# A change to a kernel

A Trainium2 kernel in raw Bass. Each change is traced through the code before it is run; then its result is given, and at the end why.

## The inputs

From the reference program:

~~~python
kernel_name = 'mk_macaron_d2_jaxref_r8_e0b0c8'
~~~

The reference program's inputs, by name, type and shape:

~~~text
L0_attn_x: float32 [4, 512, 128]
L0_attn_wq: float32 [128, 128]
L0_attn_wk: float32 [128, 128]
L0_attn_wv: float32 [128, 128]
L0_attn_out_w: float32 [128, 128]
L0_attn_out_b: float32 [128]
L0_ffn_q_node_w: float32 [15, 128]
L0_ffn_q_node_b: float32 [15]
L0_ffn_q_w1: float32 [16, 128, 64]
L0_ffn_q_b1: float32 [16, 64]
L0_ffn_q_w2: float32 [16, 64, 128]
L0_ffn_q_b2: float32 [16, 128]
L0_ffn_k_node_w: float32 [15, 128]
L0_ffn_k_node_b: float32 [15]
L0_ffn_k_w1: float32 [16, 128, 64]
L0_ffn_k_b1: float32 [16, 64]
L0_ffn_k_w2: float32 [16, 64, 128]
L0_ffn_k_b2: float32 [16, 128]
L0_ffn_v_node_w: float32 [15, 128]
L0_ffn_v_node_b: float32 [15]
L0_ffn_v_w1: float32 [16, 128, 64]
L0_ffn_v_b1: float32 [16, 64]
L0_ffn_v_w2: float32 [16, 64, 128]
L0_ffn_v_b2: float32 [16, 128]
L1_attn_norm_w: float32 [128]
L1_attn_W_in: float32 [128, 512]
L1_attn_conv_w: float32 [256, 4]
L1_attn_conv_b: float32 [256]
L1_attn_W_x: float32 [256, 96]
L1_attn_W_dt: float32 [64, 256]
L1_attn_b_dt: float32 [256]
L1_attn_A_log: float32 [256, 16]
L1_attn_D: float32 [256]
L1_attn_W_out: float32 [256, 128]
L1_ffn_gate_w: float32 [8, 128]
L1_ffn_gate_bias: float32 [8]
L1_ffn_w1: float32 [8, 256, 128]
L1_ffn_w2: float32 [8, 128, 256]
L1_ffn_w3: float32 [8, 256, 128]
L1_ffn_sw1: float32 [256, 128]
L1_ffn_sw2: float32 [128, 256]
L1_ffn_sw3: float32 [256, 128]
~~~

## The kernel

This version passes the check below. Parts that the changes do not touch are left out, as marked.

~~~python
from contextlib import ExitStack
import numpy as np
import concourse.bass as bass
from concourse import mybir
F32 = mybir.dt.float32
F32R = mybir.dt.float32r
BF16 = mybir.dt.bfloat16
ALU = mybir.AluOpType
ACT = mybir.ActivationFunctionType
AX_X = mybir.AxisListType.X
P = 128
T = 512
NT = T // P
BATCHES = 4
PAIRS = BATCHES // 2
LEAVES, LEAF_W, TREES = 16, 64, 3
M1 = LEAVES * LEAF_W // P
STEPS = TREES * M1
EXPERTS, MLPS = 8, 9
MSTEPS = MLPS * 2
HEADS, DH, SLOTS = 16, 8, 6
NSTATE, NHALF = 16, 2
EPS = 1e-5
LEAF_SCALE = float(np.float32(1.0) / np.sqrt(P).astype(np.float32))
HEAD_SCALE = float(1.0 / np.sqrt(np.float32(DH)))
LAYERS = ["ffn", "mha", "ffn", "moe", "mamba", "moe"]
UNITS = [(kind, batch) for kind in LAYERS for batch in range(2)]
# ... lines 28 to 38 stand in the diff
        self.sem, self.kind, self.per, self.step = sem, kind, per, step
        self.made = 0
    def by(self, instruction):
        self.made += 1
        instruction.then_inc(self.sem, self.step)
    def at(self, k, i):
        assert 0 <= i < self.per and 0 <= k < COUNT[self.kind]
        return (k * self.per + i + 1) * self.step
    def whole(self):
        assert self.made == self.per * COUNT[self.kind], (self.made, self.per, self.kind)
def program(nc, A, out):
    with ExitStack() as ctx:
        def sb(name, shape, dt=F32, stack=ctx):
            return stack.enter_context(nc.sbuf_tensor(name, shape, dt))
        def sem(name):
            return ctx.enter_context(nc.semaphore(name))
        bank = ctx.enter_context(nc.psum_tensor("bank", [P, 8, T], F32))
        fw1 = [sb(f"fw1_{s}", [P, TREES, M1 * P], F32R) for s in "hl"]
        fw2 = [sb(f"fw2_{s}", [P, TREES, M1, P], F32R) for s in "hl"]
        mw = [sb(f"mw_{s}", [P, MLPS, 6, P], F32R) for s in "hl"]
        aw = [sb(f"aw_{s}", [P, 5, P], F32R) for s in "hl"]
        win = [sb(f"win_{s}", [P, 4, P], F32R) for s in "hl"]
        rw = [sb(f"rw_{s}", [P, 96 + EXPERTS], F32R) for s in "hl"]
        biasw = sb("biasw", [P, TREES * (M1 * P + P)], BF16)
        b1w = biasw[:, 0:TREES * M1 * P].rearrange("p (t n) -> p t n", t=TREES)
        b2w = biasw[:, TREES * M1 * P:].rearrange("p (t n) -> p t n", t=TREES)
        owT = sb("owT", [P, P])
        out_b = sb("out_b", [P, P])
        half = sb("half", [P, NT, EXPERTS])
        euler = sb("euler", [P, NT, EXPERTS])
        wx = sb("wx", [P, NHALF, 160])
        wdt = sb("wdt", [64, NHALF, P])
        wout = sb("wout", [P, NHALF, P])
        col = sb("col", [P, 20])
# ... lines 73 to 75 left out
        amat = sb("amat", [P, NHALF, NSTATE])
        gate_b = sb("gate_b", [P, EXPERTS])
        tri = sb("tri", [P, EXPERTS, EXPERTS])
        ident = sb("ident", [P, P])
        cbf = sb("cbf", [P, 3, P], BF16)
        identb, mask_qk, mask_kq = cbf[:, 0, :], cbf[:, 1, :], cbf[:, 2, :]
        tree = sb("tree", [96, TREES, P], BF16)
        pick = sb("pick", [96, 32], BF16)
        X = sb("X", [P, 2, NT, P])
        xn = sb("xn", [P, 2, NT, P])
        xT = [sb(f"xT_{s}", [P, 2, T], F32R) for s in "hl"]
        R = sb("R", [P, 2, TREES, T], BF16)
        xm = [R[:, p, 0:2, :].rearrange("p a t -> p (a t)").bitcast(F32).rearrange("p (t d) -> p t d", t=NT)
              for p in range(2)]
        cmp = [R[:, p, 1:3, :].rearrange("p a t -> p (a t)").bitcast(F32)
               .rearrange("p (c t a b) -> p c t a b", c=2, t=NT, a=EXPERTS) for p in range(2)]
        dbit = sb("dbit", [96, T], BF16)
        st = sb("st", [P, NT, 6])
        mv = sb("mv", [P, NT, 2])
        small = sb("small", [P, 8, NT])
        lnv, y0, ve, y2, rstd, gmax, gsum, grec = (small[:, i, :] for i in range(8))
# ... lines 97 to 113 stand in the diff
        f_k = [sb(f"f_k{c}", [P, T], F32R, s) for c in "hl"]
        f_vT = sb("f_vT", [P, T], F32, s)
# ... lines 116 to 128 left out
        a_q = sb("a_q", [P, HEADS // 2, T], BF16, s)
        a_k = sb("a_k", [P, HEADS, T], BF16, s)
# ... lines 131 to 141 left out
        a_parts = [a_p[:, 2 + side].rearrange("p a t -> p (a t)").bitcast(BF16)[:, 0:3 * T]
# ... lines 143 to 151 left out
        n_db = sb("n_db", [P, NHALF, T], F32, s)
        n_h = sb("n_h", [P, NHALF, T], F32, s)
        n_hc = sb("n_hc", [P, NHALF, T], F32, s)
        n_cs = sb("n_cs", [P, 2, T], F32, s)
        n_bc = sb("n_bc", [96, T], BF16, s)
        n_r = sb("n_r", [96, T], F32, s)
# ... lines 158 to 175 stand in the diff
        dve_step = sem("dve_step")
# ... lines 177 to 186 left out
        t_cnt = sig("t_cnt", "ffn", TREES)
# ... lines 188 to 194 stand in the diff
        f_s1 = sig("f_s1", "ffn", STEPS)
# ... lines 196 to 220 left out
        NS1, NS2 = len(SLOT1), 4 * NT * 2
        a_proj = sig("a_proj", "mha", 5)
        a_rotd = sig("a_rotd", "mha", 2)
        a_prt = sig("a_prt", "mha", 6)
# ... lines 225 to 232 stand in the diff
        a_m1 = sig("a_m1", "mha", 2 * NS1)
        a_mpt = sig("a_mpt", "mha", 2)
# ... lines 235 to 251 left out
        n_sil = sig("n_sil", "mamba", 4)
        n_xdb = sig("n_xdb", "mamba", 2)
# ... lines 254 to 270 left out
        n_scan = sig("n_scan", "mamba", 2 * NSTATE)
        n_hcs = sig("n_hcs", "mamba", 2 * NSTATE)
# ... lines 273 to 280 stand in the diff
            eng.drain().then_inc(unit_done, 1)
            if u < NU - 1:
# ... lines 283 to 306 stand in the diff
                        .then_inc(x_in, 16)
                for u, (kind, p) in enumerate(UNITS):
                    k = kth[u]
                    if kind == "mha":
                        sp.wait_ge(unit_done, 4 * u)
                        a_rld.by(sp.dma_start(rope[:], A["rope"]))
                        for odd in range(2):
# ... lines 314 to 336 stand in the diff
                            sp.wait_ge(a_mwr.sem, a_mwr.at(k, part))
                            for odd in range(2):
# ... lines 339 to 341 left out
                sp.wait_ge(unit_done, 4 * NU)
                for p in range(2):
                    sp.dma_start(out[bass.ds(j * 2 + p, 1)].rearrange("o t p d -> p (o t) d"), X[:, p]).then_inc(x_out, 16)
# ... lines 345 to 351 stand in the diff
            pool.memset(euler[:], float(np.exp(np.float32(1.0))))
            pool.memset(cparts[:], 0.0).then_inc(setup_done, 1)
            pool.wait_ge(setup_done, 3)
            def prologue(u, stage):
                if u == NU:
                    return
                kind, p = UNITS[u]
                k = kth[u]
                if stage == "guess":
                    pool.wait_ge(g_var.sem, g_var.at(u, 0))
                    g_rsq.by(nc.gpsimd.tensor_tensor(y0, ve, half[:, :, 0], ALU.pow))
# ... lines 363 to 371 stand in the diff
                for u, (kind, p) in enumerate(UNITS):
# ... lines 373 to 383 left out
                    if kind == "mha":
                        a_fill.by(nc.gpsimd.memset(a_v[:, :, :, DH:32], 1.0))
                        for odd in (1, 0):
                            pool.wait_ge(a_fill.sem, a_fill.at(k, 1 - odd))
# ... lines 388 to 392 left out
                    if kind == "mamba":
# ... lines 394 to 398 left out
                        for n in range(2 * NSTATE):
# ... lines 400 to 406 left out
                            if m == 1 and n // 2 in POOL_STAGES:
                                prologue(u + 1, POOL_STAGES[n // 2])
# ... lines 409 to 423 stand in the diff
                    return
                kind, p = UNITS[u]
                k = kth[u]
                if stage == "high":
                    act.wait_ge(g_tr.sem, g_tr.at(u, 0))
                    g_xh.by(act.activation(xT[0][:, p, :], bank[:, 7, :], ACT.Copy,
                                           scale=norm_w if kind == "mamba" else 1.0))
            def ffn(j, u, k):
                for i in range(STEPS + 1):
# ... lines 433 to 439 left out
                    if i in (11, 19):
                        t = (11, 19).index(i)
                        act.wait_ge(f_s2.sem, f_s2.at(k, M1 * t + M1 - 1))
# ... lines 443 to 480 left out
            def mha(j, u, k):
                for side in range(2):
                    for c in range(3):
                        if c == 0:
                            act.wait_ge(a_rotd.sem, a_rotd.at(k, side))
# ... lines 486 to 495 stand in the diff
                    act.wait_ge(a_s2.sem, a_s2.at(k, s_))
                    if s_ >= 4:
                        act.wait_ge(a_pv.sem, a_pv.at(k, (s_ - 4) // 2))
# ... lines 499 to 507 left out
            def max_rows(k, part):
                act.wait_ge(a_mtr.sem, a_mtr.at(k, part))
# ... lines 510 to 515 left out
            def mamba(j, u, k):
# ... lines 517 to 519 left out
                for m in range(2):
                    act.wait_ge(n_in.sem, n_in.at(k, 2 + m))
                    n_sil.by(act.activation(n_sz[:, m, :], bank[:, 2 + m, :], ACT.Silu))
# ... lines 523 to 528 stand in the diff
                n_bc1.by(act.activation(n_bc[:], bank[0:96, 5, :], ACT.Copy))
# ... lines 530 to 537 left out
                for n in range(NSTATE):
# ... lines 539 to 543 left out
                    if n >= 2:
                        act.wait_ge(n_hcs.sem, n_hcs.at(k, 2 * n - 3))
# ... lines 546 to 554 stand in the diff
                for u, (kind, p) in enumerate(UNITS):
                    {"ffn": ffn, "moe": moe, "mha": mha, "mamba": mamba}[kind](j, u, kth[u])
                    unit_end(act, j, u)
# ... lines 558 to 580 stand in the diff
            def step(j, ins):
                steps[0] += 1
                ins.then_inc(dve_step, 1)
                dve.wait_ge(dve_step, steps[0])
            def newton(j):
                step(j, V.tensor_tensor(y2, y0, y0, ALU.mult))
                step(j, V.tensor_tensor(y2, y2, ve, ALU.mult))
                step(j, V.tensor_scalar(y2, y2, -0.5, 1.5, ALU.mult, ALU.add))
# ... lines 589 to 595 stand in the diff
                kind, p = UNITS[u]
                k = kth[u]
                if stage == "stats":
# ... lines 599 to 606 stand in the diff
                    dve.wait_ge(g_rsq.sem, g_rsq.at(u, 0))
                    newton(j)
# ... lines 609 to 620 stand in the diff
                    else:
                        g_xn.by(ins)
                if stage == "rms" and kind == "mamba":
                    dve.wait_ge(r_rsq.sem, r_rsq.at(k, 0))
                    dve.wait_ge(r_var.sem, r_var.at(k, 0))
# ... lines 626 to 633 stand in the diff
                    g_xl.by(V.scalar_tensor_tensor(xT[1][:, p, :], bank[:, 7, :], norm_w if kind == "mamba" else 1.0,
                                                   xT[0][:, p, :].bitcast(F32), ALU.mult, ALU.subtract))
# ... lines 636 to 643 left out
                if kind == "moe":
                    if stage == "first":
                        dve.wait_ge(e_log.sem, e_log.at(k, 0))
# ... lines 647 to 673 stand in the diff
                step(j, V.tensor_copy(cparts[:, :, 32:40], gr1))
                step(j, V.tensor_tensor(gr2, gr1, cparts[:, :, 32:40], ALU.subtract))
                e_prt.by(V.tensor_copy(cparts[:, :, 64:72], gr2))
            def add_rows(j, p, src, scale=1.0):
                V.scalar_tensor_tensor(flat(X[:, p]), src, scale, flat(X[:, p]), ALU.mult, ALU.add)
# ... lines 679 to 725 left out
            def mha(j, u, k, p):
                V.tensor_tensor(X[:, p], X[:, p], out_b[:].unsqueeze(1).to_broadcast([P, NT, P]), ALU.add)
                dve.wait_ge(a_rld.sem, a_rld.at(k, 0))
                for side in range(2):
                    s_ = HEAD_SCALE if side == 0 else 1.0
                    for c in range(2):
                        dve.wait_ge(a_proj.sem, a_proj.at(k, 2 * side + c))
# ... lines 733 to 757 left out
            def residual(k, side, c):
                dve.wait_ge(a_prt.sem, a_prt.at(k, 3 * side + c))
                a_res.by(V.tensor_tensor(a_rot[side][0], a_rot[side][0], a_parts[side][:, c, :], ALU.subtract))
            def maxima(k, which):
                for s_ in which:
                    part, (qt, h0, nh) = s_ // NS1, SLOT1[s_ % NS1]
                    w = (qt + 1) * P
                    dve.wait_ge(a_s1.sem, a_s1.at(k, s_))
                    src = bank[:, 4 + s_ % 2, 0:nh * w].rearrange("p (h w) -> p h w", w=w)
                    a_m1.by(V.tensor_reduce(a_mx[:, part, qt, h0:h0 + nh], src, AX_X, ALU.max, negate=True))
            def max_parts(j, k, part):
                dve.wait_ge(a_m1.sem, a_m1.at(k, part * NS1 + NS1 - 1))
# ... lines 770 to 774 left out
            def mamba(j, u, k, p):
# ... lines 776 to 798 left out
                dve.wait_ge(n_sil.sem, n_sil.at(k, 3))
# ... lines 800 to 809 left out
                dve.wait_ge(n_sil.sem, n_sil.at(k, 3))
                n_dtxs.by(V.tensor_tensor(n_dtx[:], n_dt[:], n_xc[:], ALU.mult))
                dve.wait_ge(n_dtxs.sem, n_dtxs.at(k, 0))
                for n in range(NSTATE):
# ... lines 814 to 819 left out
                    for m in range(NHALF):
# ... lines 821 to 823 left out
                        if n >= 1:
                            dve.wait_ge(n_hcs.sem, n_hcs.at(k, i - 2))
                        n_scan.by(V.tensor_tensor_scan(n_h[:, m, :], n_da[:, m, :], n_db[:, m, :], 0.0,
# ... lines 827 to 840 stand in the diff
                    prologue(j, 0, stage)
                for u, (kind, p) in enumerate(UNITS):
# ... lines 843 to 845 left out
        def _(pe):
            mm = nc.tensor.matmul
            pe.wait_ge(setup_done, 3)
# ... lines 849 to 854 left out
            def rows(dst, src, idn):
# ... lines 856 to 858 left out
            def back(b, src):
                return rows(lambda t: bank[:, b, t * P:(t + 1) * P], lambda t: src[:, t * P:(t + 1) * P], ident[:])
            def prologue(j, u, stage):
                if u == NU:
                    return
                kind, p = UNITS[u]
                k = kth[u]
                if stage == "turn":
                    pe.wait_ge(g_xn.sem, g_xn.at(u, 0))
                    src = xm[p] if kind == "mamba" else xn[:, p]
                    g_tr.by(rows(lambda t: bank[:, 7, t * P:(t + 1) * P], lambda t: src[:, t, :], ident[:]))
                if kind == "ffn":
                    if stage == "first":
                        pe.wait_ge(g_xl.sem, g_xl.at(u, 0))
                        t_sc.by(product(bank[0:96, 7, :], [rw[0][:, 0:96], rw[1][:, 0:96]], xs(p)))
                    if stage == "second":
                        pe.wait_ge(t_bit.sem, t_bit.at(k, 0))
                        t_cnt.by(mm(bank[:, 7, :], tree[:, 0, :], dbit[:], start=True, stop=True))
                    if stage in ("third", "fourth"):
                        t = ("third", "fourth").index(stage) + 1
                        pe.wait_ge(t_sel.sem, t_sel.at(k, t - 1))
                        t_cnt.by(mm(bank[:, 7, :], tree[:, t, :], dbit[:], start=True, stop=True))
                if kind == "moe":
                    if stage == "first":
                        pe.wait_ge(g_xl.sem, g_xl.at(u, 0))
                        for t in range(NT):
                            x = [xT[c][:, p, t * P:(t + 1) * P] for c in range(2)]
# ... lines 886 to 892 stand in the diff
            def ready(j, u):
                kind, p = UNITS[u]
                pe.wait_ge(g_xl.sem, g_xl.at(u, 0))
            def ffn(j, u, k, p):
                x = xs(p)
                ready(j, u)
                pe.wait_ge(t_sel.sem, t_sel.at(k, TREES - 1))
# ... lines 900 to 955 left out
            def moe(j, u, k, p):
# ... lines 957 to 980 left out
                pe.wait_ge(m_ts.sem, m_ts.at(k, 2 * EXPERTS - 1))
                pe.wait_ge(m_hs.sem, m_hs.at(k, MSTEPS - 1))
                m_ytr.by(back(0, m_yT))
            def mha(j, u, k, p):
# ... lines 985 to 988 left out
                for t in range(NT):
                    ins = product(bank[:, 4, t * P:(t + 1) * P], [xT[c][:, p, t * P:(t + 1) * P] for c in range(2)],
                                  [aw[c][:, 4, :] for c in range(2)])
# ... lines 992 to 998 stand in the diff
                for s_ in range(NS1):
# ... lines 1000 to 1005 stand in the diff
                        w = T - kt * P
                        if s_ % (NS2 // 2) == 0:
                            pe.wait_ge(a_mld.sem, a_mld.at(k, 1 + 2 * (s_ // (NS2 // 2))))
                        if s_ >= 2:
                            pe.wait_ge(a_e2.sem, a_e2.at(k, s_ - 2))
                        for n in range(2):
                            h = 4 * g + 2 * pair + n
                            b = 2 * (s_ % 2) + n
                            mm(bank[:, b, 0:w], a_k[:, h, kt * P:(kt + 1) * P], a_q[:, h // 2, kt * P:T],
# ... lines 1015 to 1021 stand in the diff
                        turn_max(k, 1)
                    if s_ >= 3 and s_ % 2 == 1:
# ... lines 1024 to 1028 left out
                        for c in range(4):
                            ring = (2 * q_ + c // 2) % 4
                            ins = mm(bank[32 * c:32 * c + 32, 6, kt * P:T], a_v[:, kt, 4 * g + c, :],
# ... lines 1032 to 1037 left out
                pe.wait_ge(a_m1.sem, a_m1.at(k, 2 * NS1 - 1))
# ... lines 1039 to 1043 left out
            def score_slot(k, s_):
                part, (qt, h0, nh) = s_ // NS1, SLOT1[s_ % NS1]
                w = (qt + 1) * P
                b = 4 + s_ % 2
                if s_ >= 2:
                    pe.wait_ge(a_m1.sem, a_m1.at(k, s_ - 2))
                for n in range(nh):
                    h = 8 * part + h0 + n
                    mm(bank[:, b, n * w:(n + 1) * w], a_q[:, h // 2, qt * P:(qt + 1) * P], a_k[:, h, 0:w],
                       start=True, stop=False)
                    ins = mm(bank[:, b, n * w + qt * P:(n + 1) * w], identb, mask_qk, start=False, stop=True)
                a_s1.by(ins)
            def turn_max(k, part):
                pe.wait_ge(a_mpt.sem, a_mpt.at(k, part))
# ... lines 1058 to 1066 left out
            def mamba(j, u, k, p):
                x = xs(p)
# ... lines 1069 to 1079 stand in the diff
                pe.wait_ge(n_bcp.sem, n_bcp.at(k, 0))
                pe.wait_ge(n_poss.sem, n_poss.at(k, 0))
                pe.wait_ge(n_abss.sem, n_abss.at(k, 1))
                for n in range(NSTATE + 2):
# ... lines 1084 to 1092 left out
                    if n >= 2:
                        for m in range(2):
                            pe.wait_ge(n_hcs.sem, n_hcs.at(k, 2 * n - 4 + m))
                            n_ya.by(mm(bank[:, 2 + m, :], ident[:], n_hc[:, m, :], start=n == 2, stop=n == NSTATE + 1))
# ... lines 1097 to 1107 stand in the diff
                for u, (kind, p) in enumerate(UNITS):
                    {"ffn": ffn, "moe": moe, "mha": mha, "mamba": mamba}[kind](j, u, kth[u], p)
                    unit_end(pe, j, u)
        for signal in signals:
            signal.whole()
def constants():
    f, half = np.float32, P // 2
# ... lines 1115 to 1119 left out
    eye = np.eye(P, dtype=f)
    later = np.arange(P)[None, :] > np.arange(P)[:, None]
    mask_qk = np.where(later, f(-1e9), f(0))
    mask_kq = np.where(later.T, f(-1e9), f(0))
# ... lines 1124 to 1133 left out
    tree = np.zeros((96, TREES, P), f)
    thr = np.full(P, -0.5, f)
    thr[0:32] = 0.5
    for t in range(TREES):
# ... lines 1138 to 1144 stand in the diff
    pick = np.zeros((96, 32), f)
    for c in range(3):
        pick[32 * c:32 * c + 32] = np.eye(32, dtype=f)
    tri = np.broadcast_to(np.tril(np.ones((EXPERTS, EXPERTS), f), -1), (P, EXPERTS, EXPERTS))
    bf = np.dtype("bfloat16")
    def parts(v):
        got = []
        for _ in range(3):
# ... lines 1153 to 1159 left out
    for n, part in enumerate(parts(slopes)):
# ... lines 1161 to 1163 left out
    for n, part in enumerate(parts(-slopes[:, None] * pos[None, :])):
        q_rows[9 + n] = part
        k_rows[9 + n] = 1
# ... lines 1167 to 1173 stand in the diff
    by_dim = np.arange(P).reshape(HEADS // 2, 2, DH).transpose(1, 2, 0).reshape(-1)
    f = np.float32
    def zeros(*shape):
        return np.zeros(shape, f)
# ... lines 1178 to 1184 stand in the diff
        fw2[:, t] = a[f"L0_ffn_{n}_w2"].reshape(M1, P, P).transpose(1, 0, 2)
        rw[:, 32 * t:32 * t + LEAVES - 1] = a[f"L0_ffn_{n}_node_w"].T
# ... lines 1187 to 1194 left out
    mw = zeros(P, MLPS, 6, P)
# ... lines 1196 to 1206 left out
    wx = a["L1_attn_W_x"].reshape(NHALF, P, 96).transpose(1, 0, 2)
# ... lines 1208 to 1211 left out
    col[:, 0], col[:, 2] = thr, a["L1_attn_norm_w"]
    col[:, 5:13] = a["L1_attn_conv_w"].reshape(NHALF, P, 4).transpose(1, 0, 2).reshape(P, 8)
# ... lines 1214 to 1220 stand in the diff
    import concourse.bacc as _bacc
# ... lines 1222 to 1233 left out
~~~

## The check

Each version is built for the chip and then run in the instruction-level simulator with its race detector on. The run must end, and the outputs must be finite and agree with the reference within bounds. A version can fail by a data race, a semaphore race, a deadlock, NaN or inf, wrong values, a read of memory that it has not written, or a refusal by the build. The simulator fills memory that was never written with NaN and refuses most reads of bytes that still belong to an earlier tile. The race detector takes semaphore waits and drains, with what follows from them, as order. Queue order serves between TensorE's matmuls and transposes, except in the row-tile case below; on another engine it does not order a compute instruction's write after an earlier compute instruction's read, whatever the distance. It also counts as data races, when nothing orders them, two engines on one PSUM bank and 32-partition quadrant, reads included; two matmuls from different row tiles of one tiling mode into one bank and quadrant; and two Pool instructions in which different Q7 cores both read or both write the same 16 partitions, the cores being counted from each operand's start partition. A wait on an engine's compute instruction covers its earlier compute instructions. Most reads of SBUF or PSUM bytes last written under another tensor's name are refused, padding included.

## Change 1, to the kernel above

~~~diff
--- before.py
+++ after.py
@@ -28,11 +28,12 @@
 COUNT = {kind: sum(1 for u in UNITS if u[0] == kind) for kind in LAYERS}
 COUNT["unit"] = len(UNITS)
 PART_RUNS = [(0, 3, 0), (3, 2, 1), (5, 1, 2)]
-MAX2 = 11
-DVE_STAGES = {1: "stats", 3: "rows", 5: "rms", 8: "low", 10: "first", 12: "second", 14: "third", 16: "fourth"}
+EARLY, MAX2 = 7, 9
+DVE_STAGES = {1: "stats", 3: "rows", 5: "rms", 8: "low", 10: "first", 12: "second", 13: "scores", 14: "third",
+              15: "combine", 16: "fourth", 17: "row"}
 ACT_STAGES = {7: "high"}
-POOL_STAGES = {1: "guess", 3: "rms", 10: "exp"}
-PE_STAGES = {6: "turn", 9: "first", 11: "second", 13: "third", 15: "fourth"}
+POOL_STAGES = {1: "guess", 3: "rms", 10: "exp", 11: "exp2"}
+PE_STAGES = {6: "turn", 9: "first", 11: "second", 13: "third", 15: "fourth", 16: "weights"}
 MAX_ROW = SLOTS * DH
 class Signal:
     def __init__(self, sem, kind, per, step=1):
@@ -97,17 +98,28 @@
         gbuf = sb("gbuf", [P, 8, NT, EXPERTS])
         glog, gexp, gsc, gbi, grank, gcmb, gr1, gr2 = (gbuf[:, i] for i in range(8))
         cparts = sb("cparts", [P, NT, 96], BF16)
-        lo_stack = ExitStack()
-        stage_w = [sb("stage_fw1", [P, TREES, M1 * P], stack=lo_stack),
-                   sb("stage_fw2", [P, TREES, M1, P], stack=lo_stack),
-                   X[:].rearrange("p a t d -> p (a t) d")[:, 0:5],
-                   xn[:, 0], xn[:, 1, 0, 0:96 + EXPERTS],
-                   sb("stage_mw", [P, MLPS, 6, P], stack=lo_stack)]
-        lo_stack.close()
-        lo_stack = ExitStack()
-        stage_b = sb("stage_b", [P, TREES * (M1 * P + P)], stack=lo_stack)
-        rest_b = sb("rest_b", [P, TREES * (M1 * P + P)], stack=lo_stack)
-        lo_stack.close()
+        s = ExitStack()
+        stage_fw1 = sb("stage_fw1", [P, TREES, M1 * P], F32, s)
+        stage_fw2 = sb("stage_fw2", [P, TREES, M1, P], F32, s)
+        stage_b = sb("stage_b", [P, TREES * (M1 * P + P)], F32, s)
+        rest_b = sb("rest_b", [P, TREES * (M1 * P + P)], F32, s)
+        stage_m8 = sb("stage_m8", [P, 6 * P], F32, s)
+        s.close()
+        stage_ma, stage_mb = stage_fw1[:].rearrange("p t n -> p (t n)"), stage_fw2[:].rearrange("p t m d -> p (t m d)")
+        spare = R[:].rearrange("p a b t -> p (a b t)").bitcast(F32)
+        stage_aw, stage_win, stage_rw = spare[:, 0:640], spare[:, 640:1152], spare[:, 1152:1152 + 96 + EXPERTS]
+        mwf = [mw[c][:].rearrange("p e n d -> p (e n d)") for c in range(2)]
+        HALF_MW = EXPERTS * 3 * P
+        splits = [("fw1_in", [fw1[c][:].rearrange("p t n -> p (t n)") for c in range(2)],
+                   stage_fw1[:].rearrange("p t n -> p (t n)")),
+                  ("fw2_in", [fw2[c][:].rearrange("p t m d -> p (t m d)") for c in range(2)],
+                   stage_fw2[:].rearrange("p t m d -> p (t m d)")),
+                  ("small_in", [aw[c][:].rearrange("p n d -> p (n d)") for c in range(2)], stage_aw),
+                  ("small_in", [win[c][:].rearrange("p n d -> p (n d)") for c in range(2)], stage_win),
+                  ("small_in", [rw[c][:] for c in range(2)], stage_rw),
+                  ("small_in", [mwf[c][:, 2 * HALF_MW:] for c in range(2)], stage_m8[:]),
+                  ("mwa_in", [mwf[c][:, 0:HALF_MW] for c in range(2)], stage_ma),
+                  ("mwb_in", [mwf[c][:, HALF_MW:2 * HALF_MW] for c in range(2)], stage_mb)]
         s = ExitStack()
         f_h = [sb(f"f_h{c}", [P, 4, T], F32R, s) for c in "hl"]
         f_q = [sb(f"f_q{c}", [P, T], F32R, s) for c in "hl"]
@@ -158,18 +170,20 @@
         s.close()
         n_cv = n_cor = n_hc
         n_abs, n_u, n_ln, n_low, n_pos = n_db, n_h, n_da, n_cs, n_dtx
-        n_yT = n_cs[:, 0, :]
         parts_dram = nc.dram_tensor("parts_dram", [2, 2, 3, P // 2, T], BF16, kind="Internal").ap()
         max_dram = nc.dram_tensor("max_dram", [2, 24, T], BF16, kind="Internal").ap()
         signals = []
         def sig(name, kind, per, step=1):
             signals.append(Signal(sem(name), kind, per, step))
             return signals[-1]
-        loaded = sem("loaded")
+        arrived = {name: sem(name) for name in ("fw1_in", "bias_in", "fw2_in", "small_in", "mwa_in", "mwb_in")}
         split_done = sem("split_done")
         setup_done = sem("setup_done")
         pair_done = sem("pair_done")
-        dve_set = sem("dve_set")
+        low_done = sem("low_done")
+        bias_act = sem("bias_act")
+        bias_dve = sem("bias_dve")
+        amat_done = sem("amat_done")
         unit_done = sem("unit_done")
         x_in = sem("x_in")
         x_out = sem("x_out")
@@ -188,7 +202,7 @@
         t_sel = sig("t_sel", "ffn", TREES)
         e_log = sig("e_log", "moe", 1)
         e_sub = sig("e_sub", "moe", 1)
-        e_exp = sig("e_exp", "moe", 1)
+        e_exp = sig("e_exp", "moe", 2)
         e_prt = sig("e_prt", "moe", 1)
         e_tr = sig("e_tr", "moe", 1)
         e_row = sig("e_row", "moe", 1)
@@ -225,8 +239,8 @@
         a_res = sig("a_res", "mha", 4)
         a_fill = sig("a_fill", "mha", 3)
         a_vok = sig("a_vok", "mha", 1)
-        a_wr = sig("a_wr", "mha", 4, 16)
-        a_ld = sig("a_ld", "mha", 12, 16)
+        a_wr = [sig(f"a_wr_{s}", "mha", 2, 16) for s in "qk"]
+        a_ld = [sig(f"a_ld_{s}", "mha", 6, 16) for s in "qk"]
         a_rld = sig("a_rld", "mha", 1, 16)
         a_cst = sig("a_cst", "mha", 4, 16)
         a_s1 = sig("a_s1", "mha", 2 * NS1)
@@ -273,8 +287,6 @@
         n_ya = sig("n_ya", "mamba", 2 * NSTATE)
         n_y = sig("n_y", "mamba", 1)
         n_o = sig("n_o", "mamba", 1)
-        n_oc = sig("n_oc", "mamba", 1)
-        n_otr = sig("n_otr", "mamba", 1)
         kth = [sum(1 for v in UNITS[:u] if v[0] == UNITS[u][0]) for u in range(len(UNITS))]
         NU = len(UNITS)
         def unit_end(eng, j, u):
@@ -283,24 +295,46 @@
                 eng.wait_ge(unit_done, 4 * (u + 1))
             else:
                 eng.wait_ge(pair_done, j + 1)
+        def stack_parts(eng, k, side):
+            for odd in range(2):
+                a_wr[side].by(eng.dma_start(parts_dram[side, odd].rearrange("c r t -> r c t"),
+                                            a_parts[side][64 * odd:64 * odd + 64]))
+            eng.wait_ge(a_wr[side].sem, a_wr[side].at(k, 1))
+            for odd in range(2):
+                src = parts_dram[side, odd].rearrange("c (d h) t -> c d h t", d=DH)
+                for slot, n, part in PART_RUNS:
+                    r = 64 * odd + DH * slot
+                    if side == 0:
+                        rows = src[part].rearrange("d h t -> (d h t)").unsqueeze(0).to_broadcast([n, DH * (HEADS // 2) * T])
+                        dst = a_q[r:r + n * DH].rearrange("r h t -> r (h t)")
+                    else:
+                        rows, dst = src[0:n].rearrange("c d h t -> (c d) h t"), a_k[r:r + n * DH, odd::2]
+                    a_ld[side].by(eng.dma_start(dst, rows))
         def flat(ap):
             return ap.rearrange("p a b -> p (a b)")
         numbers = [x.num for x in (unit_done, x_in, x_out, dve_step)] + [x.sem.num for x in signals]
         assert numbers == list(range(unit_done.num, unit_done.num + len(numbers)))
         block = ctx.enter_context(nc.Block())
+        NSMALL = 17
         @block.sync
         def _(sp):
-            weights = [(stage_w[0], "fw1"), (stage_w[1], "fw2"), (stage_w[2], "aw"), (stage_w[3], "win"),
-                       (stage_w[4], "rw"), (stage_w[5], "mw")]
-            rest = [(owT, "owT"), (wx, "wx"), (wdt, "wdt"), (wout, "wout"), (col, "col"), (amat, "a_log"),
-                    (gate_b, "gate_b"), (tri, "tri"), (ident, "ident"), (out_b, "out_b"),
-                    (cbf, "cbf"), (tree, "tree"), (pick, "pick")]
-            for dst, name in weights + rest:
-                sp.dma_start(dst[:], A[name]).then_inc(loaded, 16)
-            sp.dma_start(biasw[0:32, :], A["leaf_mask"]).then_inc(loaded, 16)
-            sp.wait_ge(split_done, 7)
-            sp.wait_ge(dve_set, 6)
-            sp.dma_start(stage_b[:], A["bias"]).then_inc(loaded, 16)
+            def load(dst, name, signal, part=slice(None)):
+                sp.dma_start(dst, A[name][:, part] if name == "mw" else A[name]).then_inc(arrived[signal], 16)
+            load(splits[0][2], "fw1", "fw1_in")
+            load(stage_b[:], "bias", "bias_in")
+            load(splits[1][2], "fw2", "fw2_in")
+            small = [(stage_aw, "aw"), (stage_win, "win"), (stage_rw, "rw")] + \
+                    [(t[:], name) for t, name in ((owT, "owT"), (wx, "wx"), (wdt, "wdt"), (wout, "wout"), (col, "col"),
+                                                  (amat, "a_log"), (gate_b, "gate_b"), (tri, "tri"), (ident, "ident"),
+                                                  (out_b, "out_b"), (cbf, "cbf"), (tree, "tree"), (pick, "pick"))]
+            assert len(small) + 1 == NSMALL
+            for dst, name in small:
+                load(dst, name, "small_in")
+            load(stage_m8[:], "mw", "small_in", slice(2 * HALF_MW, None))
+            sp.wait_ge(low_done, 1)
+            load(stage_ma, "mw", "mwa_in", slice(0, HALF_MW))
+            sp.wait_ge(low_done, 2)
+            load(stage_mb, "mw", "mwb_in", slice(HALF_MW, 2 * HALF_MW))
             with sp.Fori(0, PAIRS) as j:
                 for p in range(2):
                     sp.dma_start(X[:, p], A["x"][bass.ds(j * 2 + p, 1)].rearrange("o t p d -> p (o t) d")) \
@@ -314,23 +348,8 @@
                             r = 64 * odd + MAX_ROW
                             a_cst.by(sp.dma_start(a_q[r:r + 16], A["q_rows"][:, odd]))
                             a_cst.by(sp.dma_start(a_k[r:r + 16, odd::2], A["k_rows"][:, odd]))
-                        for side in range(2):
-                            sp.wait_ge(a_prt.sem, a_prt.at(k, 3 * side + 2))
-                            for odd in range(2):
-                                a_wr.by(sp.dma_start(parts_dram[side, odd].rearrange("c r t -> r c t"),
-                                                     a_parts[side][64 * odd:64 * odd + 64]))
-                            sp.wait_ge(a_wr.sem, a_wr.at(k, 2 * side + 1))
-                            for odd in range(2):
-                                src = parts_dram[side, odd].rearrange("c (d h) t -> c d h t", d=DH)
-                                for slot, n, part in PART_RUNS:
-                                    r = 64 * odd + DH * slot
-                                    if side == 0:
-                                        rows = src[part].rearrange("d h t -> (d h t)").unsqueeze(0) \
-                                            .to_broadcast([n, DH * (HEADS // 2) * T])
-                                        dst = a_q[r:r + n * DH].rearrange("r h t -> r (h t)")
-                                    else:
-                                        rows, dst = src[0:n].rearrange("c d h t -> (c d) h t"), a_k[r:r + n * DH, odd::2]
-                                    a_ld.by(sp.dma_start(dst, rows))
+                        sp.wait_ge(a_prt.sem, a_prt.at(k, 2))
+                        stack_parts(sp, k, 0)
                         for part in range(2):
                             sp.wait_ge(a_mok.sem, a_mok.at(k, part))
                             a_mwr.by(sp.dma_start(max_dram[part], a_mT[:, part]))
@@ -345,7 +364,6 @@
                 sp.wait_ge(x_out, 32)
                 sp.sem_clear(range(numbers[0], numbers[-1] + 1))
                 sp.sem_inc(pair_done, 1)
-        NLOAD = 20
         @block.gpsimd
         def _(pool):
             pool.memset(half[:], -0.5)
@@ -363,9 +381,10 @@
                 if stage == "rms" and kind == "mamba":
                     pool.wait_ge(r_var.sem, r_var.at(k, 0))
                     r_rsq.by(nc.gpsimd.tensor_tensor(y0, ve, half[:, :, 0], ALU.pow))
-                if stage == "exp" and kind == "moe":
+                if stage in ("exp", "exp2") and kind == "moe":
                     pool.wait_ge(e_sub.sem, e_sub.at(k, 0))
-                    e_exp.by(nc.gpsimd.tensor_tensor(gexp, euler[:], glog, ALU.pow))
+                    t = 0 if stage == "exp" else 2
+                    e_exp.by(nc.gpsimd.tensor_tensor(gexp[:, t:t + 2], euler[:, t:t + 2], glog[:, t:t + 2], ALU.pow))
             with pool.Fori(0, PAIRS) as j:
                 prologue(0, "guess")
                 prologue(0, "exp")
@@ -409,15 +428,30 @@
                     unit_end(pool, j, u)
         @block.scalar
         def _(act):
-            act.wait_ge(loaded, 16 * NLOAD)
-            for dst, src in ((fw1, stage_w[0]), (fw2, stage_w[1]), (aw, stage_w[2]), (win, stage_w[3]),
-                             (rw, stage_w[4]), (mw, stage_w[5])):
-                nc.scalar.activation(dst[0][:], src[:], ACT.Copy).then_inc(split_done, 1)
-            nc.scalar.activation(amat[:], amat[:], ACT.Exp).then_inc(split_done, 1)
-            act.wait_ge(split_done, 7)
-            nc.scalar.mul(amat[:], amat[:], -1.0).then_inc(split_done, 1)
-            act.wait_ge(split_done, 8)
-            nc.scalar.activation(amat[:], amat[:], ACT.Copy).then_inc(setup_done, 1)
+            def arrival(signal):
+                act.wait_ge(arrived[signal], 16 * (NSMALL if signal == "small_in" else 1))
+            def bias_part(first, src):
+                bias_rows = biasw[first:P]
+                nc.scalar.activation(bias_rows, src[first:P], ACT.Copy).then_inc(bias_act, 1)
+            for n, (signal, dst, src) in enumerate(splits):
+                arrival(signal)
+                nc.scalar.activation(dst[0], src, ACT.Copy).then_inc(split_done, 1)
+                if n == 0:
+                    arrival("bias_in")
+                    bias_part(0, stage_b)
+                if n == 1:
+                    act.wait_ge(bias_dve, 1)
+                    bias_part(64, rest_b)
+                if n == 5:
+                    act.wait_ge(bias_dve, 2)
+                    bias_part(96, rest_b)
+                    nc.scalar.activation(amat[:], amat[:], ACT.Exp).then_inc(amat_done, 1)
+                    act.wait_ge(amat_done, 1)
+                    nc.scalar.mul(amat[:], amat[:], -1.0).then_inc(amat_done, 1)
+            act.wait_ge(split_done, len(splits))
+            act.wait_ge(amat_done, 2)
+            act.wait_ge(bias_act, 3)
+            act.drain().then_inc(setup_done, 1)
             act.wait_ge(setup_done, 3)
             def prologue(j, u, stage):
                 if u == NU:
@@ -486,10 +520,13 @@
                         else:
                             act.wait_ge(a_res.sem, a_res.at(k, 2 * side + c - 1))
                         a_prt.by(act.activation(a_parts[side][:, c, :], a_rot[side][0], ACT.Copy))
+                act.wait_ge(a_prt.sem, a_prt.at(k, 5))
+                stack_parts(nc.scalar, k, 1)
                 for stage in ACT_STAGES.values():
                     prologue(j, u + 1, stage)
                 max_rows(k, 0)
-                act.wait_ge(a_wr.sem, a_wr.at(k, 3))
+                for side in range(2):
+                    act.wait_ge(a_wr[side].sem, a_wr[side].at(k, 1))
                 for s_ in range(NS2):
                     g, kt = s_ // (2 * NT), s_ // 2 % NT
                     w = T - kt * P
@@ -523,6 +560,7 @@
                 for m in range(2):
                     act.wait_ge(n_cvs.sem, n_cvs.at(k, m))
                     n_sil.by(act.activation(n_xc[:, m, :], n_cv[:, m, :], ACT.Silu))
+                act.activation(lnv, half[:, 0, 0:NT], ACT.Exp)
                 act.wait_ge(n_xdb.sem, n_xdb.at(k, 0))
                 n_dtc.by(act.activation(n_dtr[:], bank[0:64, 4, :], ACT.Copy))
                 act.wait_ge(n_xdb.sem, n_xdb.at(k, 1))
@@ -546,9 +584,6 @@
                     n_csc.by(act.activation(n_cs[:, n % 2, :], bank[:, n % 2, :], ACT.Copy))
                     if n in ACT_STAGES:
                         prologue(j, u + 1, ACT_STAGES[n])
-                act.wait_ge(n_o.sem, n_o.at(k, 0))
-                act.wait_ge(n_hcs.sem, n_hcs.at(k, 2 * NSTATE - 1))
-                n_oc.by(act.activation(n_yT, bank[:, 6, :], ACT.Copy))
             with act.Fori(0, PAIRS) as j:
                 for stage in ACT_STAGES.values():
                     prologue(j, 0, stage)
@@ -558,23 +593,19 @@
         @block.vector
         def _(dve):
             V = nc.vector
-            dve.wait_ge(loaded, 16 * NLOAD)
-            for n, (dst, src) in enumerate(((fw1, stage_w[0]), (fw2, stage_w[1]), (aw, stage_w[2]), (win, stage_w[3]),
-                                            (rw, stage_w[4]), (mw, stage_w[5]))):
+            for n, (_, dst, src) in enumerate(splits):
                 dve.wait_ge(split_done, n + 1)
-                V.tensor_tensor(dst[1][:], src[:], dst[0][:].bitcast(F32), ALU.subtract).then_inc(dve_set, 1)
-            dve.wait_ge(loaded, 16 * (NLOAD + 1))
-            count = [6]
-            def set_step(ins):
-                count[0] += 1
-                ins.then_inc(dve_set, 1)
-                dve.wait_ge(dve_set, count[0])
-            V.tensor_copy(biasw[32:64, :], stage_b[32:64, :])
-            set_step(V.tensor_copy(biasw[64:128, :], stage_b[64:128, :]))
-            set_step(V.tensor_tensor(rest_b[64:128, :], stage_b[64:128, :], biasw[64:128, :], ALU.subtract))
-            set_step(V.tensor_copy(biasw[64:128, :], rest_b[64:128, :]))
-            set_step(V.tensor_tensor(rest_b[96:128, :], rest_b[96:128, :], biasw[96:128, :], ALU.subtract))
-            set_step(V.tensor_copy(biasw[96:128, :], rest_b[96:128, :]))
+                V.tensor_tensor(dst[1], src, dst[0].bitcast(F32), ALU.subtract).then_inc(low_done, 1)
+                if n == 0:
+                    dve.wait_ge(bias_act, 1)
+                    V.tensor_tensor(rest_b[64:128, :], stage_b[64:128, :], biasw[64:128, :], ALU.subtract) \
+                        .then_inc(bias_dve, 1)
+                if n == 1:
+                    dve.wait_ge(bias_act, 2)
+                    V.tensor_tensor(rest_b[96:128, :], rest_b[96:128, :], biasw[96:128, :], ALU.subtract) \
+                        .then_inc(bias_dve, 1)
+            dve.wait_ge(low_done, len(splits))
+            dve.wait_ge(bias_dve, 2)
             V.memset(ve, 1.0).then_inc(setup_done, 1)
             dve.wait_ge(setup_done, 3)
             steps = [0]
@@ -589,7 +620,11 @@
                 step(j, V.tensor_tensor(rstd, y2, y0, ALU.mult))
             def stats(j, src):
                 for t in range(NT):
-                    step(j, V.bn_stats(st[:, t, :], src[:, t, :]))
+                    ins = V.bn_stats(st[:, t, :], src[:, t, :])
+                step(j, ins)
+                for t in range(NT):
+                    ins = V.bn_aggr(mv[:, t, :], st[:, t, :])
+                step(j, ins)
             def prologue(j, u, stage):
                 if u == NU:
                     return
@@ -599,8 +634,6 @@
                     if u < 2:
                         dve.wait_ge(x_in, 32)
                     stats(j, X[:, p])
-                    for t in range(NT):
-                        step(j, V.bn_aggr(mv[:, t, :], st[:, t, :]))
                     g_var.by(V.tensor_scalar(ve, mv[:, :, 1], EPS, None, ALU.add))
                 if stage == "rows":
                     dve.wait_ge(g_var.sem, g_var.at(u, 0))
@@ -609,12 +642,9 @@
                     for t in range(NT):
                         ins = V.tensor_scalar(xn[:, p, t, :], X[:, p, t, :], mv[:, t, 0:1], rstd[:, t:t + 1],
                                               ALU.subtract, ALU.mult)
-                        if t < NT - 1 or kind == "mamba":
-                            step(j, ins)
                     if kind == "mamba":
+                        step(j, ins)
                         stats(j, xn[:, p])
-                        for t in range(NT):
-                            step(j, V.bn_aggr(mv[:, t, :], st[:, t, :]))
                         step(j, V.tensor_tensor(y2, mv[:, :, 0], mv[:, :, 0], ALU.mult))
                         step(j, V.tensor_tensor(y2, y2, mv[:, :, 1], ALU.add))
                         r_var.by(V.tensor_scalar(ve, y2, EPS, None, ALU.add))
@@ -626,8 +656,6 @@
                     newton(j)
                     for t in range(NT):
                         ins = V.tensor_scalar(xm[p][:, t, :], xn[:, p, t, :], rstd[:, t:t + 1], None, ALU.mult)
-                        if t < NT - 1:
-                            step(j, ins)
                     g_xn.by(ins)
                 if stage == "low":
                     dve.wait_ge(g_xh.sem, g_xh.at(u, 0))
@@ -647,27 +675,33 @@
                         raw = bank[:, 7, 0:NT * EXPERTS].rearrange("p (t e) -> p t e", t=NT)
                         step(j, V.tensor_reduce(gmax, raw, AX_X, ALU.max))
                         e_sub.by(V.tensor_tensor(glog, raw, per_token(gmax), ALU.subtract))
-                    if stage == "second":
-                        dve.wait_ge(e_exp.sem, e_exp.at(k, 0))
-                        route(j, cmp[p])
+                    if stage == "scores":
+                        dve.wait_ge(e_exp.sem, e_exp.at(k, 1))
+                        scores(j)
                     if stage == "third":
+                        ranks(j, cmp[p])
+                    if stage == "combine":
+                        combine(j)
+                    if stage == "row":
                         dve.wait_ge(e_tr.sem, e_tr.at(k, 0))
                         e_row.by(V.tensor_copy(R[0:96, p, 0, :], bank[0:96, 7, 0:T // 2].bitcast(BF16)))
             def per_token(v):
                 return v.unsqueeze(2).to_broadcast([P, NT, EXPERTS])
-            def route(j, cmp):
+            def scores(j):
                 step(j, V.tensor_reduce(gsum, gexp, AX_X, ALU.add))
                 step(j, V.reciprocal(grec, gsum))
                 step(j, V.tensor_tensor(gsc, gexp, per_token(grec), ALU.mult))
                 step(j, V.tensor_tensor(gbi, gsc, gate_b[:].unsqueeze(1).to_broadcast([P, NT, EXPERTS]), ALU.add))
+            def ranks(j, cmp):
                 full = [P, NT, EXPERTS, EXPERTS]
                 other = gbi.unsqueeze(2).to_broadcast(full)
                 own = gbi.unsqueeze(3).to_broadcast(full)
-                step(j, V.tensor_tensor(cmp[:, 0], other, own, ALU.is_gt))
+                V.tensor_tensor(cmp[:, 0], other, own, ALU.is_gt)
                 step(j, V.tensor_tensor(cmp[:, 1], other, own, ALU.is_equal))
                 step(j, V.tensor_tensor(cmp[:, 1], cmp[:, 1], tri[:].unsqueeze(1).to_broadcast(full), ALU.mult))
                 step(j, V.tensor_tensor(cmp[:, 0], cmp[:, 0], cmp[:, 1], ALU.add))
                 step(j, V.tensor_reduce(grank, cmp[:, 0], AX_X, ALU.add))
+            def combine(j):
                 step(j, V.scalar_tensor_tensor(gcmb, grank, 1.5, gsc, ALU.is_lt, ALU.mult))
                 step(j, V.tensor_copy(cparts[:, :, 0:8], gcmb))
                 step(j, V.tensor_tensor(gr1, gcmb, cparts[:, :, 0:8], ALU.subtract))
@@ -827,14 +861,16 @@
                                                        ALU.mult, ALU.add))
                     if n in DVE_STAGES:
                         prologue(j, u + 1, DVE_STAGES[n])
+                for at in range(NSTATE, NSTATE + 2):
+                    prologue(j, u + 1, DVE_STAGES[at])
                 dve.wait_ge(n_ya.sem, n_ya.at(k, 2 * NSTATE - 1))
                 dve.wait_ge(n_scan.sem, n_scan.at(k, 2 * NSTATE - 1))
                 for m in range(2):
                     step(j, V.scalar_tensor_tensor(n_db[:, m, :], n_xc[:, m, :], d_skip[:, m:m + 1], bank[:, 2 + m, :],
                                                    ALU.mult, ALU.add))
                 n_y.by(V.tensor_tensor(n_db[:], n_db[:], n_sz[:], ALU.mult))
-                dve.wait_ge(n_otr.sem, n_otr.at(k, 0))
-                add_rows(j, p, bank[:, 4, :])
+                dve.wait_ge(n_o.sem, n_o.at(k, 0))
+                add_rows(j, p, bank[:, 6, :])
             with dve.Fori(0, PAIRS) as j:
                 steps[0] = 0
                 for stage in DVE_STAGES.values():
@@ -886,7 +922,7 @@
                             ins = product(bank[:, 7, t * EXPERTS:(t + 1) * EXPERTS], x,
                                           [rw[0][:, 96:104], rw[1][:, 96:104]])
                         e_log.by(ins)
-                    if stage == "third":
+                    if stage == "weights":
                         pe.wait_ge(e_prt.sem, e_prt.at(k, 0))
                         tr = bank[0:96, 7, 0:T // 2].bitcast(BF16)
                         e_tr.by(rows(lambda t: tr[:, t * P:(t + 1) * P], lambda t: cparts[:, t, :], identb))
@@ -992,7 +1028,8 @@
                 a_proj.by(ins)
                 for stage in PE_STAGES.values():
                     prologue(j, u + 1, stage)
-                pe.wait_ge(a_ld.sem, a_ld.at(k, 11))
+                for side in range(2):
+                    pe.wait_ge(a_ld[side].sem, a_ld[side].at(k, 5))
                 pe.wait_ge(a_cst.sem, a_cst.at(k, 3))
                 pe.wait_ge(a_fill.sem, a_fill.at(k, 2))
                 pe.wait_ge(a_vok.sem, a_vok.at(k, 0))
@@ -1000,6 +1037,9 @@
                     score_slot(k, s_)
                 turn_max(k, 0)
                 done = NS1
+                while done < NS1 + EARLY:
+                    score_slot(k, done)
+                    done += 1
                 for s_ in range(NS2 + 3):
                     if s_ < NS2:
                         g, kt, pair = s_ // (2 * NT), s_ // 2 % NT, s_ % 2
@@ -1015,7 +1055,7 @@
                                start=True, stop=False)
                             ins = mm(bank[:, b, 0:P], identb, mask_kq, start=False, stop=True)
                         a_s2.by(ins)
-                    while done < min(2 * NS1, NS1 + 2 * (s_ + 1)):
+                    while done < min(2 * NS1, NS1 + EARLY + 3 * (s_ + 1) // 2):
                         score_slot(k, done)
                         done += 1
                     if s_ == MAX2:
@@ -1069,11 +1109,12 @@
                 ready(j, u)
                 for n in range(4):
                     n_in.by(product(bank[:, n, :], [win[c][:, n, :] for c in range(2)], x))
-                pe.wait_ge(n_sil.sem, n_sil.at(k, 3))
-                for n, (b, c0, c1) in enumerate(((4, 0, 64), (5, 64, 160))):
-                    for m in range(2):
+                for m in range(2):
+                    pe.wait_ge(n_sil.sem, n_sil.at(k, 2 + m))
+                    for b, c0, c1 in ((4, 0, 64), (5, 64, 160)):
                         ins = mm(bank[0:c1 - c0, b, :], wx[:, m, c0:c1], n_xc[:, m, :], start=m == 0, stop=m == 1)
-                    n_xdb.by(ins)
+                        if m == 1:
+                            n_xdb.by(ins)
                 pe.wait_ge(n_dtc.sem, n_dtc.at(k, 0))
                 for m in range(2):
                     n_dtp.by(mm(bank[:, m, :], wdt[:, m, :], n_dtr[:], start=True, stop=True))
@@ -1097,11 +1138,11 @@
                     if n in PE_STAGES:
                         prologue(j, u + 1, PE_STAGES[n])
                 pe.wait_ge(n_y.sem, n_y.at(k, 0))
-                for m in range(2):
-                    ins = mm(bank[:, 6, :], wout[:, m, :], n_db[:, m, :], start=m == 0, stop=m == 1)
+                for t in range(NT):
+                    for m in range(2):
+                        ins = mm(bank[:, 6, t * P:(t + 1) * P], n_db[:, m, t * P:(t + 1) * P], wout[:, m, :],
+                                 start=m == 0, stop=m == 1)
                 n_o.by(ins)
-                pe.wait_ge(n_oc.sem, n_oc.at(k, 0))
-                n_otr.by(back(4, n_yT))
             with pe.Fori(0, PAIRS) as j:
                 for stage in PE_STAGES.values():
                     prologue(j, 0, stage)
@@ -1138,7 +1179,7 @@
         tree[32 * t:32 * t + LEAVES, t, 0:LEAVES] = -path
         for c in range(1, 4):
             tree[32 * t:32 * t + LEAVES, t, 32 * c:32 * c + LEAVES] = path
-    big = np.zeros((32, TREES * (M1 * P + P)), f)
+    big = np.zeros((P, TREES * (M1 * P + P)), f)
     for t in range(TREES):
         for leaf in range(LEAVES):
             big[leaf, t * M1 * P + leaf * LEAF_W:t * M1 * P + (leaf + 1) * LEAF_W] = -2.0 ** 100
@@ -1167,7 +1208,7 @@
     def by_parity(rows):
         return rows.reshape(16, HEADS // 2, 2, T).transpose(0, 2, 1, 3).astype(bf)
     return {"rope": rope, "ident": eye, "tri": tri,
-            "cbf": np.stack([eye, mask_qk, mask_kq], 1).astype(bf), "tree": tree.astype(bf), "leaf_mask": big.astype(bf),
+            "cbf": np.stack([eye, mask_qk, mask_kq], 1).astype(bf), "tree": tree.astype(bf), "bias": big,
             "pick": pick.astype(bf), "q_rows": by_parity(q_rows), "k_rows": by_parity(k_rows)}, thr
 def layouts(a):
     const, thr = constants()
@@ -1178,7 +1219,7 @@
     d = dict(const)
     d["rope"] = const["rope"][by_dim]
     d["x"] = a["L0_attn_x"].reshape(BATCHES, NT, P, P)
-    fw1, fw2, bias = zeros(P, TREES, M1 * P), zeros(P, TREES, M1, P), zeros(P, TREES * (M1 * P + P))
+    fw1, fw2, bias = zeros(P, TREES, M1 * P), zeros(P, TREES, M1, P), const["bias"]
     rw, col = zeros(P, 96 + EXPERTS), zeros(P, 20)
     for t, n in enumerate("qkv"):
         fw1[:, t] = a[f"L0_ffn_{n}_w1"].transpose(1, 0, 2).reshape(P, -1)
@@ -1214,7 +1255,8 @@
     for at, name in ((13, "conv_b"), (15, "b_dt"), (17, "D")):
         col[:, at:at + 2] = a[f"L1_attn_{name}"].reshape(NHALF, P).T
     d["gate_b"] = np.broadcast_to(a["L1_ffn_gate_bias"], (P, EXPERTS))
-    d.update(fw1=fw1, fw2=fw2, bias=bias, rw=rw, col=col, mw=mw)
+    d.update(fw1=fw1.reshape(P, -1), fw2=fw2.reshape(P, -1), bias=bias, rw=rw, col=col, mw=mw.reshape(P, -1))
+    d["aw"], d["win"] = d["aw"].reshape(P, -1), d["win"].reshape(P, -1)
     return d
 def kernel(**inputs):
     import numpy as _np
~~~

### Trace

**Step 1. Hunks in order.**
- Stage tables: EARLY=7, MAX2=9; router work split over more stages; new Pool "exp2" and PE "weights".
- Staging: new stage_fw1, stage_fw2, stage_b, rest_b, stage_m8; views on R; a `splits` list.
- Semaphores: `arrived`, low_done, bias_act, bias_dve, amat_done; n_yT goes.
- e_exp per 2; a_wr and a_ld become pairs; n_oc and n_otr go.
- stack_parts, SP loads, SP's mha part.
- Pool exp halves; ACT setup; ACT stack_parts; an extra Exp into lnv; ACT's last mamba copy goes.
- DVE setup, stats, rows and rms with fewer steps; router in pieces; mamba tail reads bank 6.
- PE: "weights", a_ld waits, early score slots, n_xdb order, output product per token block.
- Host: bias array carries the mask rows; flat weight shapes.

**Step 2. Space.** The staging stack holds 12288 + 12288 + 13824 + 13824 + 3072 = 55296 B per partition. Printed persistent tensors: fw1 and fw2 49152, mw 55296, aw 5120, win 4096, rw 832, biasw 6912, owT and out_b 1024, half and euler 256, wx, wdt and wout 3328, col 80, amat through pick 2528, X and xn 8192, xT 8192, R 6144, dbit 1024, st, mv and small 256, gbuf and cparts 1792. The sum is 154224; with staging 209520. The Trainium skill's SBUF page leaves about 208 KiB, 212992 B. With staging the margin is about 3 KiB, less whatever lines 73 to 75 allocate, which are left out. The printed bytes fit.

**Step 3. Shapes of the splits.** HALF_MW = 8·3·128 = 3072, the width of stage_fw1 and of stage_fw2. mw has 9·6·128 = 6912 columns, so the tail is 768 = stage_m8. R as fp32 has 1536 columns; the views end at 1256. The host flattens fw1, fw2, aw, win and mw to match. `small` has 3 + 13 = 16 entries, plus stage_m8 gives NSMALL = 17, and ACT waits for all 17·16. stage_ma keeps the name of stage_fw1, so no name mismatch occurs.

**Step 4. Can mwa overwrite fw1 too early?** SP waits `low_done` 1. DVE raises it after reading stage_fw1, and DVE had waited split_done 1, which follows ACT's read. The same holds for 2 and mwb. ACT reaches n=6 without owing DVE anything beyond bias_dve 2, which DVE gives at n=1. There is no cycle.

**Step 5. Bias parts.** ACT writes biasw[0:128] (bias_act 1). DVE subtracts rows 64 up into rest_b (bias_dve 1). ACT copies rows 64 up (bias_act 2). DVE then subtracts rows 96 up in place; its own earlier write is ordered through bias_dve 1 to bias_act 2, and ACT's read of rest_b is finished. ACT copies rows 96 up after bias_dve 2. Start partitions 64 and 96 span 64 and 32 rows. Rows 0:32 now come as fp32 -2^100, exact in bf16. The host lines that fill the other rows are left out.

**Step 6. End of setup.** ACT waits split_done 8, amat_done 2 and bias_act 3, then drains into setup_done. DVE waits low_done 8 and bias_dve 2. PE waits setup_done 3, so weights and small loads are ordered before it. X is no longer staging, so SP's first X load has no earlier accessor. R's staging reads end before DVE's first write there.

**Step 7. Fewer steps in DVE.** Four bn_stats then a wait on the last cover st before bn_aggr; the same holds for mv. In rows, mamba steps the last tensor_scalar before mv is rewritten. For other kinds the next bn_aggr follows a step wait, which covers the mv reads. In rms, g_xn on the last write covers all four. In ranks, cmp[:,0] and cmp[:,1] are disjoint; the wait on the second covers the first before the add.

**Step 8. Router pipeline, unit 9 into unit 10 (mamba into moe).** PE "first" at n=9 gives e_log; DVE at 10 gives e_sub; Pool at 10 and 11 writes gexp[0:2] and [2:4]. DVE at 13 waits e_exp.at(k,1), which covers both. e_prt comes at DVE 15, PE "weights" at 16, DVE "row" at 17 in the added tail. PE's loop goes to 17, so 16 is reached. DVE's scan 11 needs n_hcs 20 and 21; Pool's exp then needs e_sub from DVE n=10, already issued. No wait looks forward. Pool's lines in the other units and the moe loops' ends are left out; `whole()` would catch a missing call there.

**Step 9. The extra Exp.** `act.activation(lnv, half[:, 0, 0:NT], ACT.Exp)` has [128,4] on both sides. half is written by Pool before setup_done. No printed line reads lnv, and repeats are split by the unit-end drain.

**Step 10. Mamba output.** For each t, lhsT = n_db[:, m, 128 tokens] and rhs = wout[:, m, :], giving tokens by features in bank 6. That equals the old product followed by its transpose. Each `start` clears the bits of all of bank 6, but the earlier blocks are complete, and the PSUM page says that data stay. DVE waits n_o and reads bank 6; PE writes it next after the unit end. n_oc and n_otr lose both waiters and producers.

**Step 11. n_xdb.** n_sil 0,1 are n_sz and 2,3 are n_xc, so `2 + m` matches. The groups in banks 4 and 5 are interleaved but in different banks. The increments come at m=1, bank 4 first, as ACT expects.

**Step 12. Key and query stacking.** Each side has 2 writes and 6 loads; at(k,1) and at(k,5) ask for full counts. ACT waits a_prt 5 before reading a_parts[1]. Before exp reuses that space it waits both a_wr signals. PE waits both a_ld signals. parts_dram[1] from the earlier unit was read before PE's wait there and the unit end. All increments precede SP's clear. The assertion on consecutive numbers holds, since the new setup semaphores precede unit_done.

**Step 13. Early score slots.** The widths 128, 256, 384 and 512 suggest NS1 = 2+4+8+8 = 22. PE issues slots 22 to 28 at once, each behind a_m1 s−2. In the loop: s=0 allows 29+1=30, s=4 allows 36, s=9 allows 29+15=44, all of them. turn_max(k,1) at s=9 comes after that while loop, and its a_mpt needs all of a_m1. Next, a_mld 3 is needed at s=16, seven slots later.

**Step 14. A bank question.** Formerly the wait on a_mld 1 stood between turn_max(k,0) and slot 22; now it does not. Would ACT's read of the turned maxima meet slots in banks 4 or 5? turn_max's bank is in the left-out lines 1058 to 1066, and max_rows is cut too. No printed line shows a conflict; the doubt remains open. DVE's order between the two parts of maxima is also left out.

**Step 15. Weighing.** Every printed wait has its producer and no printed access is unordered. The riskiest new access is the score slots right after turn_max(k,0); for banks 4 and 5 themselves it is closed by `pe.wait_ge(a_m1.sem, a_m1.at(k, s_ - 2))`, with the bank of turn_max unseen. The close SBUF total comes second. The forecast is a pass, with a PSUM race as the likeliest alternative.

Verdict before the run: it passes the check (chance of passing: 72 in 100).

### Result

The version passed the check.

## Why change 1 passed

A near version read memory that it had not written, or went out of bounds:

~~~text
RuntimeError: Attempt to read data for sbuf tensor n_tab (id: 90) accessed memory that's potentially conflicting with
  - a_p (line 53, 
~~~

From that version to this one:

~~~diff
--- before.py
+++ after.py
@@ -168,5 +168,4 @@
         n_bc = sb("n_bc", [96, T], BF16, s)
         n_r = sb("n_r", [96, T], F32, s)
-        n_tab = sb("n_tab", [1, 1], F32, s)
         s.close()
         n_cv = n_cor = n_hc
@@ -562,5 +561,5 @@
                     act.wait_ge(n_cvs.sem, n_cvs.at(k, m))
                     n_sil.by(act.activation(n_xc[:, m, :], n_cv[:, m, :], ACT.Silu))
-                act.activation(n_tab[:], n_tab[:], ACT.Exp)
+                act.activation(lnv, half[:, 0, 0:NT], ACT.Exp)
                 act.wait_ge(n_xdb.sem, n_xdb.at(k, 0))
                 n_dtc.by(act.activation(n_dtr[:], bank[0:64, 4, :], ACT.Copy))
~~~

The easiest place to break was the added activation in ACT's `mamba`. Its result has no printed reader; it likely serves only to bring the Exp table in early. It still reads its input, so those bytes must have been written under that name.

The near version used `act.activation(n_tab[:], n_tab[:], ACT.Exp)`. Its `n_tab` came from `sb("n_tab", [1, 1], F32, s)` in the mamba overlay, and the only printed instruction that names it is that activation. The message says that reading `n_tab` touches memory potentially conflicting with `a_p`, an attention tensor. In `UNITS`, mha runs before mamba, so the bytes likely still belonged to `a_p`. The deciding rule is in the check's text: most reads of SBUF or PSUM bytes last written under another tensor's name are refused.

This version runs `act.activation(lnv, half[:, 0, 0:NT], ACT.Exp)`. `half` is a persistent tensor outside the overlay. Pool fills it with `pool.memset(half[:], -0.5)` ahead of the memset that raises `setup_done`, and ACT passes `act.wait_ge(setup_done, 3)` first. The target `lnv` is a slice of the persistent `small`, with no printed reader. Both operands are [128, 4].

In the near version the stray value went only to `n_tab`, so on a chip it would likely change no output; not run.

The trace in hindsight. The forecast was right. Step 9 decided it: `half` is written by Pool before `setup_done`, and no printed line reads `lnv`. Step 15 nevertheless called the score slots after `turn_max` the riskiest access, not this one. Step 1 says "new stage_fw1, stage_fw2, stage_b, rest_b, stage_m8"; of these only `stage_m8` is a new tensor name, as the other four stood in the removed lines. The other counts hold on recount: 154224 + 55296 = 209520 bytes, 17 small loads, slots 22 to 28 early and 44 allowed at s=9. Step 2 left lines 73 to 75 open, and steps 8, 13 and 14 rested on left-out lines or on a guess of `NS1` = 22. The pass settles the space, the missing-call doubt and, for the simulator, the bank doubt of step 14.

To carry over. When a dummy activation is added whose result is unused, check that its input was already written under its own name, above all if the tensor lies in a region shared with an earlier phase.
